# A change to a kernel

A Trainium2 kernel in Tile for eight cores. Each change is traced through the code before it is run; then its result is given, and at the end why.

## The inputs

From the reference program:

~~~python
kernel_name = 'mk_sandwich_d1_jaxref_r2_9a5a61'
~~~

The reference program's inputs, by name, type and shape, before any split over the cores:

~~~text
L0_attn_x: bfloat16 [2, 4096, 512]
L0_attn_w_qkv: bfloat16 [1536, 512]
L0_attn_w_proj: bfloat16 [512, 512]
L0_attn_b_proj: bfloat16 [512]
L0_ffn_Wq: bfloat16 [512, 512]
L0_ffn_Wk: bfloat16 [512, 512]
L0_ffn_Wv: bfloat16 [512, 512]
L0_ffn_Wqa: bfloat16 [512, 64]
L0_ffn_Wqb: bfloat16 [64, 512]
L0_ffn_Wka: bfloat16 [512, 64]
L0_ffn_Wkb: bfloat16 [64, 512]
L0_ffn_Wg1a: bfloat16 [512, 16]
L0_ffn_Wg1b: bfloat16 [16, 512]
L0_ffn_bg1: bfloat16 [512]
L0_ffn_Wg2a: bfloat16 [512, 16]
L0_ffn_Wg2b: bfloat16 [16, 512]
L0_ffn_bg2: bfloat16 [512]
L0_ffn_We: bfloat16 [512, 4]
L0_ffn_Wga: bfloat16 [512, 64]
L0_ffn_Wgb: bfloat16 [64, 512]
L0_ffn_norm_w: bfloat16 [64]
L0_ffn_Wo: bfloat16 [512, 512]
~~~

## The kernel

This version passes the check below. Parts that the changes do not touch are left out, as marked.

~~~python
from concourse import mybir, bass
import concourse.tile as tile
F = mybir.ActivationFunctionType
A = mybir.AluOpType
X = mybir.AxisListType
f32 = mybir.dt.float32
bf = mybir.dt.bfloat16
NCH = 8
P = 128
D = 512
GROUPS = [list(range(8))]
LN_EPS = 1e-5
ATT_EPS = 1.1920928955078125e-07
P_ATT = "L0_attn_"
P_FFN = "L0_ffn_"
def input_shard_spec():
    return {"L0_attn_x": ("core_a", ("core_b", "hbm"), None)}
def kernel(tc, ins, outs):
    nc = tc.nc
    v, s, g, pe, sy = nc.vector, nc.scalar, nc.gpsimd, nc.tensor, nc.sync
    out = outs[0]
    pid = nc.vector.partition_id()
    def order(prev, cur):
        if prev is not None:
            tc.add_manual_dep(
                cur.ins,
                prev.ins.name,
                mybir.DependencyInfo(mybir.DependencyClass.NoSync, mybir.DependencyReason.DATA),
                reason="psum group order",
            )
        return cur
    with tc.sbuf_pool(name="const", bufs=1) as cp, \
# ... lines 33 to 35 left out
        def mm(shape=(P, 512), dt=f32):
            return pm.tile(list(shape), dt, tag="mm", name="mm")
        def pipe(fn, n, lag=1):
            live, i, step = [], 0, 0
            while live or i < n:
                if i < n and step % lag == 0:
                    live.append(fn(i))
                    i += 1
                step += 1
                keep = []
                for t in live:
                    try:
                        next(t)
                        keep.append(t)
                    except StopIteration:
                        pass
                live = keep
        early = tc.sbuf_pool(name="early", bufs=1)
        er = early.__enter__()
        xs = cp.tile([P, NCH, D], bf, name="xs")
        xv = ins["L0_attn_x"][0].rearrange("(c p) d -> p c d", p=P)
        wraw = er.tile([P, 16, D], bf, name="wraw")
        wqkv = ins["L0_attn_w_qkv"].rearrange("(o p) d -> p o d", p=P)
        def xload(i):
            sy.dma_start(out=xs[:, 2 * i:2 * i + 2, :], in_=xv[:, 2 * i:2 * i + 2, :])
        xload(0)
        sy.dma_start(out=wraw[:, 4:8, :], in_=wqkv[:, 4:8, :])
        sy.dma_start(out=wraw[:, 8:12, :], in_=wqkv[:, 8:12, :])
        for i in range(1, 4):
            xload(i)
        sy.dma_start(out=wraw[:, 0:4, :], in_=wqkv[:, 0:4, :])
        sy.dma_start(out=wraw[:, 12:16, :], in_=ins["L0_attn_w_proj"].rearrange("(o p) d -> p o d", p=P))
        def wload(name):
            t = cp.tile([P, 4, D], bf, name="w_" + name)
            sy.dma_start(out=t[:], in_=ins[P_FFN + name].rearrange("(k p) d -> p k d", p=P))
            return t
        wsm = cp.tile([P, 4, 260], bf, name="wsm")
        g.memset(wsm[:], 0.0)
        with nc.allow_non_contiguous_dma(reason="small weights"):
            for nm, c0, w in (("Wqa", 0, 64), ("Wka", 64, 64), ("Wga", 128, 64), ("Wg1a", 192, 16), ("Wg2a", 224, 16), ("We", 256, 4)):
                sy.dma_start(out=wsm[:, :, c0:c0 + w], in_=ins[P_FFN + nm].rearrange("(k p) d -> p k d", p=P))
        wb = cp.tile([P, 5, D], bf, name="wb")
        g.memset(wb[:], 0.0)
        wbq, wbk, wbg, wbz1, wbz2 = [wb[:, i, :] for i in range(5)]
        sy.dma_start(out=wb[0:64, 0, :], in_=ins[P_FFN + "Wqb"][:])
        sy.dma_start(out=wb[64:128, 1, :], in_=ins[P_FFN + "Wkb"][:])
        sy.dma_start(out=wb[0:64, 2, :], in_=ins[P_FFN + "Wgb"][:])
        sy.dma_start(out=wb[64:80, 3, :], in_=ins[P_FFN + "Wg1b"][:])
        sy.dma_start(out=wb[80:81, 3, :], in_=ins[P_FFN + "bg1"][:].unsqueeze(0))
        sy.dma_start(out=wb[96:112, 4, :], in_=ins[P_FFN + "Wg2b"][:])
        sy.dma_start(out=wb[112:113, 4, :], in_=ins[P_FFN + "bg2"][:].unsqueeze(0))
        bpc = cp.tile([P, 4], bf, name="bpc")
        with nc.allow_non_contiguous_dma(reason="bias column"):
            sy.dma_start(out=bpc[:], in_=ins["L0_attn_b_proj"].rearrange("(k p) -> p k", p=P))
        bpr = cp.tile([1, D], bf, name="bpr")
        sy.dma_start(out=bpr[:], in_=ins["L0_attn_b_proj"][:].unsqueeze(0))
        nw = cp.tile([P, 1], bf, name="nw")
        sy.dma_start(out=nw[0:64, :], in_=ins[P_FFN + "norm_w"][:].unsqueeze(1))
        sy.dma_start(out=nw[64:128, :], in_=ins[P_FFN + "norm_w"][:].unsqueeze(1))
        wq = wload("Wq")
        wo = wload("Wo")
        ident = cp.tile([P, P], bf, name="ident")
        lmask = cp.tile([P, P], bf, name="lmask")
        tm = cp.tile([P, P], bf, name="tm")
# ... lines 100 to 109 left out
        indh = cp.tile([P, 2], bf, name="indh")
# ... lines 111 to 113 left out
        bmask = cp.tile([P, 4], bf, name="bmask")
# ... lines 115 to 117 left out
        sel = cp.tile([4, 4, P], bf, name="sel")
        g.memset(sel[:], 1.0)
        g.affine_select(sel[:], sel[:], pattern=[[1, 4], [0, P]], compare_op=A.is_equal, fill=0.0, base=0, channel_multiplier=-1)
        ones1 = cp.tile([1, P], bf, name="ones1")
        g.memset(ones1[:], 1.0)
        onesb = cp.tile([P, P], bf, name="onesb")
        v.memset(onesb[:], 1.0)
        selrow = cp.tile([P, P], bf, name="selrow")
# ... lines 126 to 128 left out
        eps = cp.tile([P, 1], f32, name="eps")
        v.memset(eps[:], LN_EPS)
        hpow = cp.tile([P, 16], f32, name="hpow")
        v.memset(hpow[:, 0:8], -0.5)
        v.memset(hpow[:, 8:16], 0.5)
        mtab = cp.tile([P, 8, 4], f32, name="mtab")
# ... lines 135 to 138 left out
        mk = cp.tile([P, 4], f32, name="mk")
        v.tensor_copy(mk[:], mtab[:].rearrange("p a b -> p (a b)")[:, bass.ds(pid * 4, 4)])
        def rsqrt(dst, var, n, scale=1.0, inv=None, pool=True):
            t = wp.tile([P, 8], f32, tag="rs_t", name="rs_t")
            if pool:
                g.tensor_scalar(t[:, 0:n], var, float(scale), LN_EPS, op0=A.mult, op1=A.add)
                g.tensor_tensor(dst, t[:, 0:n], hpow[:, 0:n], op=A.pow)
                if inv is not None:
                    g.tensor_tensor(inv, t[:, 0:n], hpow[:, 8:8 + n], op=A.pow)
                return
            act(t[:, 0:n], var, F.Ln, bias=eps[:], scale=float(scale))
            act(dst, t[:, 0:n], F.Exp, scale=-0.5)
        def ln_stats(src, rs, pool=True):
            st = wp.tile([P, 6], f32, tag="ln_st", name="ln_st")
            mv = wp.tile([P, 2], f32, tag="ln_mv", name="ln_mv")
            v.bn_stats(st[:], src)
            v.bn_aggr(mv[:], st[:])
            rsqrt(rs, mv[:, 1:2], 1, pool=pool)
            return mv
        jk = er.tile([P, 4, D], bf, name="jk")
        wmean = er.tile([P, 12], f32, name="wmean")
        def centre(blk):
            for o in range(4):
                r = blk * 4 + o
                if o < 3:
                    v.tensor_scalar(jk[:, o, :], wraw[:, r, :], 1.0 / D, 0.0, op0=A.mult, op1=A.add, accum_out=wmean[:, r:r + 1])
                else:
                    s.activation(jk[:, o, :], wraw[:, r, :], F.Copy, scale=1.0 / D, accum_out=wmean[:, r:r + 1])
            for o in range(4):
                r = blk * 4 + o
                v.tensor_scalar(wraw[:, r, :], wraw[:, r, :], wmean[:, r:r + 1], None, op0=A.subtract)
        wT = er.tile([P, 4, 2048], bf, name="wT")
        cnt = [0]
        def evac(o_, i_):
            cnt[0] += 1
            if cnt[0] % 2:
                s.copy(o_, i_)
            else:
                v.tensor_copy(o_, i_)
        def wtrans(blk):
            for i in range(4):
                pt = mm((P, 512), bf)
                for o in range(4):
                    pe.transpose(pt[:, o * P:(o + 1) * P], wraw[:, blk * 4 + o, i * P:(i + 1) * P], ident[:])
                evac(wT[:, i, blk * 512:(blk + 1) * 512], pt[:])
        def transpose4(dst, src):
            pt = mm((P, 4, P), bf)
            for i in range(4):
                pe.transpose(pt[:, i, :], src[:, i * P:(i + 1) * P], ident[:])
            s.copy(dst, pt[:])
        xT = cp.tile([P, 4, NCH * P], bf, name="xT")
        cx0 = pa.tile([P, 2, 256], f32, tag="acc0", name="cx0")
        cx1 = pa.tile([P, 2, 256], f32, tag="acc1", name="cx1")
        cx = [cx0, cx1]
        vx_t = []
        for i in range(4):
            vx = er.tile([P, 4, 129], bf, name=f"vx{i}")
# ... lines 196 to 203 left out
        lgA = cp.tile([P, NCH, 4], f32, name="lgA")
        sdA = cp.tile([P, NCH], f32, name="sdA")
        def l1a(c):
            ts = slice(c * P, (c + 1) * P)
            if c > 1:
                transpose4(xT[:, :, ts], xs[:, c, :])
            st = wp.tile([P, 6], f32, tag="ln_st", name="ln_st")
            mv = wp.tile([P, 2], f32, tag="ln_mv", name="ln_mv")
            rs = wp.tile([P, 1], f32, tag="ln_rs", name="ln_rs")
            v.bn_stats(st[:], xs[:, c, :])
            v.bn_aggr(mv[:], st[:])
            rsqrt(rs[:], mv[:, 1:2], 1, inv=sdA[:, c:c + 1])
            yield
            kp = mm()
            for i in range(4):
                pe.matmul(kp[:], lhsT=xT[:, i, ts], rhs=wT[:, i, 512:1024], start=i == 0, stop=i == 3)
            kk = er.tile([P, D], bf, tag="kk", name="kk", bufs=4)
# ... lines 221 to 231 left out
            for gi in range(4):
                m = pe.matmul(cx[gi // 2][:, gi % 2, 0:129], lhsT=kk[:, gi * P:(gi + 1) * P], rhs=vx[:, gi, :],
                              start=(c == 0 and gi % 2 == 0), stop=(c == NCH - 1), skip_group_check=True)
                prev[gi // 2] = order(prev[gi // 2], m)
            yield
        pipe(l1a, NCH, 1)
        centre(0)
        wtrans(0)
        wtrans(3)
        csend = cp.tile([P, 4, 33], bf, name="csend")
        for b in range(2):
            for q in range(4):
                v.tensor_copy(csend[32 * q:32 * q + 32, 2 * b:2 * b + 2, 0:32], cx[b][32 * q:32 * q + 32, :, 32 * q:32 * q + 32])
            v.tensor_copy(csend[:, 2 * b:2 * b + 2, 32:33], cx[b][:, :, 128:129])
        call = er.tile([P, 8, 132], bf, name="call")
        with tc.collective(replica_groups=GROUPS, shared_outs=[call[:]], sems=1) as cc:
            (recv,) = cc.sems
            inc = cc.remote_dma_broadcast_einops(call[:], csend[:].rearrange("p a b -> p (a b)"), remote_sem=recv, repeat="R p f -> S p R f")
            cc.wait_inc(recv, inc, acquire=[call[:]])
        qT = er.tile([P, 4, NCH * P], bf, name="qT")
        for h in range(2):
            ts = slice(h * 512, (h + 1) * 512)
            for gi in range(4):
                qp = mm()
                for i in range(4):
                    pe.matmul(qp[:], lhsT=wT[:, i, gi * P:(gi + 1) * P], rhs=xT[:, i, ts], start=i == 0, stop=i == 3)
                s.activation(qT[:, gi, ts], qp[:], F.Relu)
        v.tensor_scalar(wq[:], wq[:], 0.125, None, op0=A.mult)
        v.tensor_scalar(wbq, wbq, 0.125, None, op0=A.mult)
        v.tensor_scalar(sdA[:], sdA[:], ATT_EPS, None, op0=A.mult)
        w2p = mm((P, 7, 4))
        for cb in range(4):
            for ob_ in range(4):
                pe.matmul(w2p[:, cb, :], lhsT=wraw[:, 12 + ob_, cb * P:(cb + 1) * P], rhs=wsm[:, ob_, 256:260], start=ob_ == 0, stop=ob_ == 3)
        for i in range(4):
            pe.matmul(w2p[:, 4, :], lhsT=onesb[:], rhs=wsm[:, i, 256:260], start=i == 0, stop=i == 3)
        for i in range(4):
            pe.matmul(w2p[0:1, 5, :], lhsT=bpc[:, i:i + 1], rhs=wsm[:, i, 256:260], start=i == 0, stop=i == 3)
        w2f = cp.tile([P, 4, 4], f32, name="w2f")
        w2 = cp.tile([P, 4, 8], bf, name="w2")
# ... lines 272 to 274 left out
        swe = cp.tile([P, 4], f32, name="swe")
        v.tensor_copy(swe[:], w2p[:, 4, :])
        bwf = cp.tile([1, 4], f32, name="bwf")
        bw = cp.tile([1, 8], bf, name="bw")
        v.tensor_copy(bwf[:], w2p[0:1, 5, :])
        v.tensor_copy(bw[:, 0:4], bwf[:])
        v.tensor_tensor(bw[:, 4:8], bwf[:], bw[:, 0:4], op=A.subtract)
        v.tensor_scalar(wo[:], wo[:], nw[:], None, op0=A.mult)
        csum = cp.tile([P, 132], f32, name="csum")
        half = (pid // 4) * (4 * 132)
        v.tensor_reduce(out=csum[:], in_=call[:].rearrange("p r f -> p (r f)")[:, bass.ds(half, 528)].rearrange("p (r f) -> p f r", r=4), op=A.add, axis=X.X)
        bd = cp.tile([P, 4, 4, 33], bf, name="bd")
        for gi in range(4):
            v.tensor_tensor(bd[:, gi], csum[:].rearrange("p (a b) -> p a b", a=4)[:, gi:gi + 1, :].to_broadcast([P, 4, 33]),
                            bmask[:].unsqueeze(2).to_broadcast([P, 4, 33]), op=A.mult)
        x1 = xs
        x3T = xT
        abs_ = cp.tile([P, 2, NCH * P], bf, name="abs")
        lgB = cp.tile([P, NCH, 8], f32, name="lgB")
        rs2 = cp.tile([P, NCH], f32, name="rs2")
        rs3 = cp.tile([P, NCH], f32, name="rs3")
        nbm = cp.tile([P, NCH], f32, name="nbm")
        sp1, sp2, tabl = [], [], []
        pre = None
        def act(*a_, **k_):
            return order(pre, s.activation(*a_, **k_))
        def resid_ln(pool, dst, yp, res, rs, onpool=True):
            mv = ln_stats(yp[:], rs, onpool)
            nb = wp.tile([P, 1], f32, tag="nb", name="nb")
            v.tensor_scalar(nb[:], mv[:, 0:1], rs, -1.0, op0=A.mult, op1=A.mult)
            yn = pool.tile([P, D], bf, tag="yn", name="yn", bufs=2)
            s.activation(yn[:], yp[:], F.Identity, bias=nb[:], scale=rs)
            g.tensor_tensor(dst, yn[:], res, op=A.add)
            return nb
        def l1b(c):
            ts = slice(c * P, (c + 1) * P)
            at = er.tile([P, D], bf, tag="at", name="at", bufs=4)
            for b in range(2):
                op = mm((P, 8, 33))
                for j in range(2):
                    gi = 2 * b + j
                    pe.matmul(op[:, 4 * j:4 * j + 4, :], lhsT=qT[:, gi, ts], rhs=bd[:, gi].rearrange("p a b -> p (a b)"), start=True, stop=True)
                z = wp.tile([P, 8], f32, tag="z", name="z")
                v.tensor_scalar(z[:], op[:, :, 32], sdA[:, c:c + 1], None, op0=A.add)
                v.reciprocal(z[:], z[:])
                v.tensor_tensor(at[:, b * 256:(b + 1) * 256].rearrange("p (a b) -> p a b", a=8), op[:, :, 0:32],
                                z[:].unsqueeze(2).to_broadcast([P, 8, 32]), op=A.mult)
            yield
            aT = er.tile([P, 4, P], bf, tag="aT", name="aT", bufs=6)
            transpose4(aT[:], at)
            yield
            yp = pa.tile([P, 512], f32, tag=f"acc{c % 2}", name="yp")
            pe.matmul(yp[:], lhsT=ones1[:], rhs=bpr[:], start=True, stop=False)
            for i in range(4):
                pe.matmul(yp[:], lhsT=aT[:, i, :], rhs=wT[:, i, 1536:2048], start=False, stop=i == 3)
            nb = resid_ln(er, x1[:, c, :], yp, xs[:, c, :], rs2[:, c:c + 1])
            yield
            mv = ln_stats(x1[:, c, :], rs3[:, c:c + 1])
            v.tensor_tensor(nbm[:, c:c + 1], nb[:], mv[:, 0:1], op=A.subtract)
            xn = er.tile([P, D], bf, tag="kk", name="xn", bufs=4)
            v.tensor_scalar(xn[:], x1[:, c, :], mv[:, 0:1], rs3[:, c:c + 1], op0=A.subtract, op1=A.mult)
            yield
            transpose4(x3T[:, :, ts], xn)
            yield
            lp = mm((P, 264))
            pv = order(None, pe.matmul(lp[:, 256:264], lhsT=ones1[:], rhs=bw[:], start=True, stop=False, skip_group_check=True))
            for i in range(4):
                pv = order(pv, pe.matmul(lp[:, 256:264], lhsT=aT[:, i, :], rhs=w2[:, i, :], start=False, stop=i == 3, skip_group_check=True))
            for m_ in range(2):
                for i in range(4):
                    pv = order(pv, pe.matmul(lp[:, m_ * P:(m_ + 1) * P], lhsT=wsm[:, i, m_ * P:(m_ + 1) * P], rhs=x3T[:, i, ts], start=False, stop=(i == 3 and m_ == 0), skip_group_check=True))
            pv = order(pv, pe.matmul(lp[:, P:2 * P], lhsT=selrow[:], rhs=onesb[:], start=False, stop=True, skip_group_check=True))
            s.copy(abs_[:, :, ts], lp[:, 0:256].rearrange("p (a b) -> p a b", a=2))
            v.tensor_copy(lgB[:, c, :], lp[:, 256:264])
            yield
            for (lst, w_, nm) in ((sp1, wbz1, "sp1"), (sp2, wbz2, "sp2")):
                zp = mm()
                pe.matmul(zp[:], lhsT=abs_[:, 1, ts], rhs=w_, start=True, stop=True)
                spt = cp.tile([P, D], bf, name=f"{nm}_{c}")
                tabl.append(s.activation(spt[:], zp[:], F.Softplus, scale=-1.0))
                lst.append(spt)
            yield
# ... lines 357 to 361 left out
        dp = late.__enter__()
        f1 = tc.sbuf_pool(name="f1", bufs=1, reuse_waits="tile")
        fp = f1.__enter__()
        wk = fp.tile([P, 4, D], bf, name="wk")
        wv = fp.tile([P, 4, D], bf, name="wv")
        sy.dma_start(out=wk[:], in_=ins[P_FFN + "Wk"].rearrange("(k p) d -> p k d", p=P))
        sy.dma_start(out=wv[:], in_=ins[P_FFN + "Wv"].rearrange("(k p) d -> p k d", p=P))
# ... lines 369 to 371 left out
        lg = cp.tile([P, NCH, 4], f32, name="lg")
# ... lines 373 to 375 left out
        lt_ = cp.tile([P, NCH, 4], f32, name="lt_")
# ... lines 377 to 379 left out
        lmx = cp.tile([P, NCH], f32, name="lmx")
        v.tensor_reduce(out=lmx[:], in_=lg[:], op=A.max, axis=X.X)
        oh = cp.tile([P, NCH, 4], f32, name="oh")
        v.tensor_tensor(oh[:], lg[:], lmx[:].unsqueeze(2).to_broadcast([P, NCH, 4]), op=A.is_equal)
        ld = cp.tile([P, NCH, 4], f32, name="ld")
        v.tensor_tensor(ld[:], lg[:], lmx[:].unsqueeze(2).to_broadcast([P, NCH, 4]), op=A.subtract)
        act(ld[:], ld[:], F.Exp)
        rw = cp.tile([P, NCH], f32, name="rw")
        v.tensor_reduce(out=rw[:], in_=ld[:], op=A.add, axis=X.X)
        v.reciprocal(rw[:], rw[:])
        ohb = cp.tile([P, NCH, 4], bf, name="ohb")
        v.tensor_copy(ohb[:], oh[:])
        rwoh = cp.tile([P, NCH, 4], bf, name="rwoh")
        v.tensor_tensor(rwoh[:], oh[:], rw[:].unsqueeze(2).to_broadcast([P, NCH, 4]), op=A.mult)
        ohh = cp.tile([P, NCH, 4, 2], bf, name="ohh")
        for h in range(2):
            v.tensor_scalar(ohh[:, :, :, h], oh[:], indh[:, h:h + 1], None, op0=A.mult)
        H = cp.tile([P, 20, 17], f32, name="H")
        v.memset(H[:, :, 16:17], 0.0)
        dd = cp.tile([P, 20, NCH], f32, name="dd")
        tme, m2, oTs = [], [], []
        S = dp.tile([P, NCH - 1, 1280], bf, name="S")
        send = dp.tile([P, 1300], bf, name="send")
        kg1T, kg2T, vs, last_exp = [], [], [], [None]
        def ph1(c):
            ts = slice(c * P, (c + 1) * P)
            kp = mm()
            for i in range(4):
                pe.matmul(kp[:], lhsT=x3T[:, i, ts], rhs=wk[:, i, :], start=i == 0, stop=i == 3)
            gm = mm()
            pe.matmul(gm[:], lhsT=tm[:], rhs=sp1[c][:], start=True, stop=True)
            eg = fp.tile([P, D], bf, tag="eg1", name="eg1", bufs=3)
            act(eg[:], gm[:], F.Exp, scale=-1.0)
            kg1 = fp.tile([P, D], bf, tag="kg1", name="kg1", bufs=3)
            v.tensor_tensor(kg1[:], kp[:], eg[:], op=A.mult)
            yield
            tp = mm((4, 2, P), bf)
            pe.transpose(tp[:, 0, :], ohb[:, c, :], ident[:])
            pe.transpose(tp[:, 1, :], rwoh[:, c, :], ident[:])
            oT = dp.tile([4, 2, P], bf, name=f"oT{c}")
# ... lines 420 to 428 left out
            t = dp.tile([P, P], bf, tag="tme", name="tme", bufs=8)
            v.tensor_tensor(t[:], Ep[:, 0, :], tm[:], op=A.mult)
            tme.append(t)
            t = dp.tile([P, P], bf, tag="m2", name="m2", bufs=8)
            v.tensor_tensor(t[:], Ep[:, 1, :], lmask[:], op=A.mult)
            m2.append(t)
            yield
            lp = mm((P, 8, 64))
            pe.matmul(lp[:], lhsT=abT[:, ts], rhs=wbk, start=True, stop=True)
            mx = wp.tile([P, 8], f32, tag="mx", name="mx")
            v.tensor_reduce(out=mx[:], in_=lp[:], op=A.max, axis=X.X)
            ls = fp.tile([P, 8, 64], f32, tag="ls", name="ls", bufs=3)
            v.tensor_tensor(ls[:], lp[:], mx[:].unsqueeze(2).to_broadcast([P, 8, 64]), op=A.subtract)
            e1 = fp.tile([P, 8, 64], bf, tag="e1", name="e1", bufs=3)
            act(e1[:], ls[:], F.Exp)
            sm = wp.tile([P, 8], f32, tag="sm", name="sm")
            v.tensor_reduce(out=sm[:], in_=e1[:], op=A.add, axis=X.X)
            v.reciprocal(sm[:], sm[:])
            v.tensor_scalar(sm[:], sm[:], rw[:, c:c + 1], None, op0=A.mult)
# ... lines 448 to 450 left out
            eg = fp.tile([P, D], bf, tag="eg2", name="eg2", bufs=3)
            last_exp[0] = act(eg[:], gm[:], F.Exp, scale=-1.0)
            kg2u = fp.tile([P, 8, 64], bf, tag="kg2u", name="kg2u", bufs=3)
            v.tensor_tensor(kg2u[:], e1[:], eg[:].rearrange("p (a b) -> p a b", a=8), op=A.mult)
            kg2 = fp.tile([P, D], bf, tag="kg2", name="kg2", bufs=3)
            g.tensor_tensor(kg2[:].rearrange("p (a b) -> p a b", a=8), kg2u[:], sm[:].unsqueeze(2).to_broadcast([P, 8, 64]), op=A.mult)
            yield
            t = dp.tile([P, 4, P], bf, tag="kg1T", name="kg1T", bufs=8)
# ... lines 459 to 461 left out
            for i in range(4):
                pe.matmul(vp[:], lhsT=x3T[:, i, ts], rhs=wv[:, i, :], start=i == 0, stop=i == 3)
            vt = dp.tile([P, D], bf, tag="vt", name="vt", bufs=8)
            s.copy(vt[:], vp[:])
            vs.append(vt)
            vm = fp.tile([P, 8, 4, 64], bf, tag="vm", name="vm", bufs=3)
            for e in range(4):
                v.tensor_scalar(vm[:, :, e, :], vt[:].rearrange("p (a b) -> p a b", a=8), oh[:, c, e:e + 1], None, op0=A.mult)
            yield
            t = dp.tile([P, 4, P], bf, tag="kg2T", name="kg2T", bufs=8)
            transpose4(t[:], kg2)
            kg2T.append(t)
            w0 = pa.tile([P, 512], f32, tag="acc0", name="w0")
            w1 = pa.tile([P, 512], f32, tag="acc1", name="w1")
# ... lines 476 to 497 left out
        cum = cp.tile([P, 16, 20], f32, name="cum")
        v.tensor_reduce(out=cum[:, 15, :], in_=H[:], op=A.add, axis=X.X)
        act(send[:, 1280:1300], cum[:, 15, :], F.Exp)
        f1.__exit__(None, None, None)
        f2 = tc.sbuf_pool(name="f2", bufs=1, reuse_waits="tile")
        fp = f2.__enter__()
        sall = nc.dram_tensor("sall", [8 * P, 1300], bf)
        with tc.collective(replica_groups=GROUPS, shared_outs=[sall[:]], sems=1) as cc:
            (recv,) = cc.sems
            inc = cc.remote_dma_broadcast_einops(sall[:], send[:], remote_sem=recv, repeat="R p f -> S (R p) f")
            cc.wait_inc(recv, inc, acquire=[sall[:]])
        sg, tabl2 = [], []
        for c in range(NCH):
            ts = slice(c * P, (c + 1) * P)
            gp = mm()
            pe.matmul(gp[:], lhsT=smT[:, ts], rhs=wbg, start=True, stop=True)
            t = dp.tile([P, D], bf, tag="sg", name="sg", bufs=8)
            tabl2.append(order(last_exp[0], s.activation(t[:], gp[:], F.Silu)))
# ... lines 516 to 521 left out
        for i in range(1, 15):
            v.tensor_tensor(cum[:, i, :], cum[:, i - 1, :], H[:, :, i], op=A.add)
        pex = cp.tile([P, 15, 20], f32, name="pex")
        act(pex[:], cum[:, 0:15, :], F.Exp)
        spre = []
        spid = sy.partition_id()
        for i in range(3):
            spre.append(fp.tile([P, 1300], bf, tag="ev", name="spre", bufs=4))
            sy.dma_start(out=spre[i][:], in_=sall[bass.ds((spid // 4) * (4 * P) + i * P, P), :])
        Sin = dp.tile([P, 20, 64], f32, name="Sin")
        tS = fp.tile([P, 20, 64], bf, tag="Sp", name="tS", bufs=1)
        dS = cp.tile([P, 20], f32, name="dS")
        def slot(i, a, b):
            return spre[i][:, a:b]
        v.tensor_scalar(Sin[:].rearrange("p a b -> p (a b)"), slot(0, 0, 1280), mk[:, 0:1], None, op0=A.mult)
        for i in (1, 2):
            v.tensor_scalar(dS[:], slot(i, 1280, 1300), -1.0, mk[:, i:i + 1], op0=A.add, op1=A.mult)
            v.tensor_scalar(dS[:], dS[:], 1.0, None, op0=A.add)
            v.tensor_tensor(tS[:], Sin[:], dS[:].unsqueeze(2).to_broadcast([P, 20, 64]), op=A.mult)
            v.scalar_tensor_tensor(Sin[:].rearrange("p a b -> p (a b)"), in0=slot(i, 0, 1280), scalar=mk[:, i:i + 1],
                                   in1=tS[:].rearrange("p a b -> p (a b)"), op0=A.mult, op1=A.add)
        def ph2(c):
            ts = slice(c * P, (c + 1) * P)
            qg = []
            for k, (spt, tmm) in enumerate(((sp1[c], tm), (sp2[c], tme[c]))):
                gT = mm((P, 4, P))
                for pr in range(4):
                    pe.matmul(gT[:, pr, :], lhsT=spt[:, pr * P:(pr + 1) * P], rhs=tmm[:], start=True, stop=True)
                eT = fp.tile([P, 4, P], bf, tag=f"eT{k}", name="eT", bufs=2)
# ... lines 551 to 559 left out
                t = fp.tile([P, 4, P], bf, tag=f"qg{k}", name="qg", bufs=2)
# ... lines 561 to 566 left out
            mkb = fp.tile([P, 4, P], bf, tag="mkb", name="mkb", bufs=2)
            s.copy(mkb[:], Mp[:])
            qm = fp.tile([P, 4, 4, P], bf, tag="qm", name="qm", bufs=2)
# ... lines 570 to 572 left out
            for k, (kT, q_, msk) in enumerate(((kg1T[c], qg[0], lmask), (kg2T[c], qg[1], m2[c]))):
                aps = [mm((P, 4, P)), mm((P, 4, P))]
                for pr in range(4):
                    for par in range(2):
                        o = 64 * par
                        pe.matmul(aps[par][:, pr, :], lhsT=kT[o:o + 64, pr, :], rhs=q_[o:o + 64, pr, :], start=True, stop=True, tile_position=(o, 0))
                for par in range(2):
                    t = fp.tile([P, 4, P], bf, tag=f"am{k}{par}", name="am", bufs=2)
                    v.tensor_tensor(t[:], aps[par][:], msk[:].unsqueeze(1).to_broadcast([P, 4, P]), op=A.mult)
                    am[k][par] = t
            St = fp.tile([P, 20, 64], bf, tag="St", name="St", bufs=2)
            Sp = fp.tile([P, 20, 64], bf, tag="Sp", name="Sp", bufs=1) if c else St
            g.tensor_tensor(Sp[:], Sin[:], pex[:, 2 * c, :].unsqueeze(2).to_broadcast([P, 20, 64]), op=A.mult)
            if c:
                v.tensor_tensor(St[:].rearrange("p a b -> p (a b)"), Sp[:].rearrange("p a b -> p (a b)"), S[:, c - 1, :], op=A.add)
            yield
            ob = fp.tile([P, 4, 2, 64], bf, tag="ob", name="ob", bufs=2)
            ss = wp.tile([P, 4, 2], f32, tag="ss", name="ss")
            if c % 2:
                ops_ = [mm((P, 4, 64)), mm((P, 4, 64))]
            else:
                ops_ = [pa.tile([P, 4, 64], f32, tag=f"acc{par}", name="op") for par in range(2)]
            pv = None
            for pr in range(4):
                for e in range(5):
                    for par in range(2):
                        o = 64 * par
                        lt = qg[0][o:o + 64, pr, :] if e == 4 else qm[o:o + 64, e, pr, :]
                        rt = St[o:o + 64, 16 + pr, :] if e == 4 else St[o:o + 64, pr * 4 + e, :]
                        pv = order(pv, pe.matmul(ops_[par][:, pr, :], lhsT=lt, rhs=rt, start=(pr == 0 and e == 0), stop=False, tile_position=(o, 0), skip_group_check=True))
            for pr in range(4):
                for par in range(2):
                    h = 2 * pr + par
                    for k in range(2):
                        pv = order(pv, pe.matmul(ops_[par][:, pr, :], lhsT=am[k][par][:, pr, :], rhs=vs[c][:, h * 64:h * 64 + 64], start=False, stop=(pr == 3 and k == 1), skip_group_check=True))
            yield
            for par in range(2):
                sq = fp.tile([P, 4, 64], bf, tag="sq", name="sq", bufs=2)
                act(sq[:], ops_[par][:], F.Square)
                v.tensor_reduce(out=ss[:, :, par], in_=sq[:], op=A.add, axis=X.X)
            rr = wp.tile([P, 8], f32, tag="rr", name="rr")
            rsqrt(rr[:], ss[:].rearrange("p a b -> p (a b)"), 8, scale=1.0 / 64, pool=False)
            gs = fp.tile([P, 4, 2, 64], bf, tag="gs", name="gs", bufs=2)
            v.tensor_tensor(gs[:].rearrange("p a b d -> p (a b) d"), sg[c][:].rearrange("p (a d) -> p a d", a=8), rr[:].unsqueeze(2).to_broadcast([P, 8, 64]), op=A.mult)
            for par in range(2):
                v.tensor_tensor(ob[:, :, par, :], ops_[par][:], gs[:, :, par, :], op=A.mult)
            yield
            oTt = fp.tile([P, 4, P], bf, tag="aT", name="oTt", bufs=2)
            transpose4(oTt[:], ob[:].rearrange("p a b d -> p (a b d)"))
            yield
            yp = mm()
            for i in range(4):
                pe.matmul(yp[:], lhsT=oTt[:, i, :], rhs=wo[:, i, :], start=i == 0, stop=i == 3)
            rsF = wp.tile([P, 1], f32, tag="ln_rs", name="rsF")
            resid_ln(fp, xs[:, c, :], yp, x1[:, c, :], rsF[:], onpool=False)
            yield
        pipe(ph2, NCH, 1)
        of = out.rearrange("b t d -> (b t) d").rearrange("(r c p) d -> c p r d", r=8, c=NCH, p=P)
        for js in ((0, 1, 2, 3), (4, 5), (6, 7)):
            ev = {j: fp.tile([P, 8, D], bf, tag="ev", name="ev", bufs=4) for j in js}
            with tc.collective(replica_groups=GROUPS, shared_outs=[ev[j][:] for j in js], sems=len(js)) as cc:
                incs = []
                for k, j in enumerate(js):
                    incs.append(cc.remote_dma_broadcast_einops(ev[j][:], xs[:, j, :], remote_sem=cc.sems[k], repeat="R p f -> S p R f"))
                for k, j in enumerate(js):
                    cc.wait_inc(cc.sems[k], incs[k], acquire=[ev[j][:]])
            for j in js:
                sy.dma_start(out=of[j], in_=ev[j][:])
        f2.__exit__(None, None, None)
        late.__exit__(None, None, None)
~~~

## The check

Each version is built for the chip and then run in the instruction-level simulator with its race detector on. The run must end, and the outputs must be finite and agree with the reference within bounds. A version can fail by a data race, a semaphore race, a deadlock, NaN or inf, wrong values, a read of memory that it has not written, or a refusal by the build. The simulator fills memory that was never written with NaN and refuses most reads of bytes that still belong to an earlier tile. Tile gives a tile its slot at its first write; tiles of one tag take their slots in the order in which the code first writes them, while other ready work may be reordered; a deadlock over slots is found when the kernel is built. The race detector takes semaphore waits and drains, with what follows from them, as order. Queue order serves between TensorE's matmuls and transposes, except in the row-tile case below; on another engine it does not order a compute instruction's write after an earlier compute instruction's read, whatever the distance. It also counts as data races, when nothing orders them, two engines on one PSUM bank and 32-partition quadrant, reads included; two matmuls from different row tiles of one tiling mode into one bank and quadrant; and two Pool instructions in which different Q7 cores both read or both write the same 16 partitions, the cores being counted from each operand's start partition. A wait on an engine's compute instruction covers its earlier compute instructions. Most reads of SBUF or PSUM bytes last written under another tensor's name are refused, padding included.

## Change 1, to the kernel above

~~~diff
--- before.py
+++ after.py
@@ -70,12 +70,12 @@
             sy.dma_start(out=t[:], in_=ins[P_FFN + name].rearrange("(k p) d -> p k d", p=P))
             return t
         wsm = cp.tile([P, 4, 260], bf, name="wsm")
-        g.memset(wsm[:], 0.0)
+        v.memset(wsm[:], 0.0)
         with nc.allow_non_contiguous_dma(reason="small weights"):
             for nm, c0, w in (("Wqa", 0, 64), ("Wka", 64, 64), ("Wga", 128, 64), ("Wg1a", 192, 16), ("Wg2a", 224, 16), ("We", 256, 4)):
                 sy.dma_start(out=wsm[:, :, c0:c0 + w], in_=ins[P_FFN + nm].rearrange("(k p) d -> p k d", p=P))
         wb = cp.tile([P, 5, D], bf, name="wb")
-        g.memset(wb[:], 0.0)
+        v.memset(wb[:], 0.0)
         wbq, wbk, wbg, wbz1, wbz2 = [wb[:, i, :] for i in range(5)]
         sy.dma_start(out=wb[0:64, 0, :], in_=ins[P_FFN + "Wqb"][:])
         sy.dma_start(out=wb[64:128, 1, :], in_=ins[P_FFN + "Wkb"][:])
@@ -139,7 +139,7 @@
         mk = cp.tile([P, 4], f32, name="mk")
         v.tensor_copy(mk[:], mtab[:].rearrange("p a b -> p (a b)")[:, bass.ds(pid * 4, 4)])
         def rsqrt(dst, var, n, scale=1.0, inv=None, pool=True):
-            t = wp.tile([P, 8], f32, tag="rs_t", name="rs_t")
+            t = wp.tile([P, 8], f32, tag="rs_t", name="rs_t", bufs=8)
             if pool:
                 g.tensor_scalar(t[:, 0:n], var, float(scale), LN_EPS, op0=A.mult, op1=A.add)
                 g.tensor_tensor(dst, t[:, 0:n], hpow[:, 0:n], op=A.pow)
@@ -149,8 +149,8 @@
             act(t[:, 0:n], var, F.Ln, bias=eps[:], scale=float(scale))
             act(dst, t[:, 0:n], F.Exp, scale=-0.5)
         def ln_stats(src, rs, pool=True):
-            st = wp.tile([P, 6], f32, tag="ln_st", name="ln_st")
-            mv = wp.tile([P, 2], f32, tag="ln_mv", name="ln_mv")
+            st = wp.tile([P, 6], f32, tag="ln_st", name="ln_st", bufs=8)
+            mv = wp.tile([P, 2], f32, tag="ln_mv", name="ln_mv", bufs=8)
             v.bn_stats(st[:], src)
             v.bn_aggr(mv[:], st[:])
             rsqrt(rs, mv[:, 1:2], 1, pool=pool)
@@ -207,8 +207,8 @@
             ts = slice(c * P, (c + 1) * P)
             if c > 1:
                 transpose4(xT[:, :, ts], xs[:, c, :])
-            st = wp.tile([P, 6], f32, tag="ln_st", name="ln_st")
-            mv = wp.tile([P, 2], f32, tag="ln_mv", name="ln_mv")
+            st = wp.tile([P, 6], f32, tag="ln_st", name="ln_st", bufs=8)
+            mv = wp.tile([P, 2], f32, tag="ln_mv", name="ln_mv", bufs=8)
             rs = wp.tile([P, 1], f32, tag="ln_rs", name="ln_rs")
             v.bn_stats(st[:], xs[:, c, :])
             v.bn_aggr(mv[:], st[:])
@@ -235,30 +235,6 @@
                 prev[gi // 2] = order(prev[gi // 2], m)
             yield
         pipe(l1a, NCH, 1)
-        centre(0)
-        wtrans(0)
-        wtrans(3)
-        csend = cp.tile([P, 4, 33], bf, name="csend")
-        for b in range(2):
-            for q in range(4):
-                v.tensor_copy(csend[32 * q:32 * q + 32, 2 * b:2 * b + 2, 0:32], cx[b][32 * q:32 * q + 32, :, 32 * q:32 * q + 32])
-            v.tensor_copy(csend[:, 2 * b:2 * b + 2, 32:33], cx[b][:, :, 128:129])
-        call = er.tile([P, 8, 132], bf, name="call")
-        with tc.collective(replica_groups=GROUPS, shared_outs=[call[:]], sems=1) as cc:
-            (recv,) = cc.sems
-            inc = cc.remote_dma_broadcast_einops(call[:], csend[:].rearrange("p a b -> p (a b)"), remote_sem=recv, repeat="R p f -> S p R f")
-            cc.wait_inc(recv, inc, acquire=[call[:]])
-        qT = er.tile([P, 4, NCH * P], bf, name="qT")
-        for h in range(2):
-            ts = slice(h * 512, (h + 1) * 512)
-            for gi in range(4):
-                qp = mm()
-                for i in range(4):
-                    pe.matmul(qp[:], lhsT=wT[:, i, gi * P:(gi + 1) * P], rhs=xT[:, i, ts], start=i == 0, stop=i == 3)
-                s.activation(qT[:, gi, ts], qp[:], F.Relu)
-        v.tensor_scalar(wq[:], wq[:], 0.125, None, op0=A.mult)
-        v.tensor_scalar(wbq, wbq, 0.125, None, op0=A.mult)
-        v.tensor_scalar(sdA[:], sdA[:], ATT_EPS, None, op0=A.mult)
         w2p = mm((P, 7, 4))
         for cb in range(4):
             for ob_ in range(4):
@@ -279,14 +255,39 @@
         v.tensor_copy(bwf[:], w2p[0:1, 5, :])
         v.tensor_copy(bw[:, 0:4], bwf[:])
         v.tensor_tensor(bw[:, 4:8], bwf[:], bw[:, 0:4], op=A.subtract)
+        centre(0)
+        wtrans(0)
+        csend = cp.tile([P, 4, 33], bf, name="csend")
+        for b in range(2):
+            for q in range(4):
+                v.tensor_copy(csend[32 * q:32 * q + 32, 2 * b:2 * b + 2, 0:32], cx[b][32 * q:32 * q + 32, :, 32 * q:32 * q + 32])
+            v.tensor_copy(csend[:, 2 * b:2 * b + 2, 32:33], cx[b][:, :, 128:129])
+        call = er.tile([P, 8, 132], bf, name="call")
+        with tc.collective(replica_groups=GROUPS, shared_outs=[call[:]], sems=1) as cc:
+            (recv,) = cc.sems
+            inc = cc.remote_dma_broadcast_einops(call[:], csend[:].rearrange("p a b -> p (a b)"), remote_sem=recv, repeat="R p f -> S p R f")
+            cc.wait_inc(recv, inc, acquire=[call[:]])
+        qT = er.tile([P, 4, NCH * P], bf, name="qT")
+        for h in range(2):
+            ts = slice(h * 512, (h + 1) * 512)
+            for gi in range(4):
+                qp = mm()
+                for i in range(4):
+                    pe.matmul(qp[:], lhsT=wT[:, i, gi * P:(gi + 1) * P], rhs=xT[:, i, ts], start=i == 0, stop=i == 3)
+                s.activation(qT[:, gi, ts], qp[:], F.Relu)
+        wtrans(3)
+        v.tensor_scalar(wq[:], wq[:], 0.125, None, op0=A.mult)
+        v.tensor_scalar(wbq, wbq, 0.125, None, op0=A.mult)
+        v.tensor_scalar(sdA[:], sdA[:], ATT_EPS, None, op0=A.mult)
         v.tensor_scalar(wo[:], wo[:], nw[:], None, op0=A.mult)
-        csum = cp.tile([P, 132], f32, name="csum")
-        half = (pid // 4) * (4 * 132)
-        v.tensor_reduce(out=csum[:], in_=call[:].rearrange("p r f -> p (r f)")[:, bass.ds(half, 528)].rearrange("p (r f) -> p f r", r=4), op=A.add, axis=X.X)
-        bd = cp.tile([P, 4, 4, 33], bf, name="bd")
-        for gi in range(4):
-            v.tensor_tensor(bd[:, gi], csum[:].rearrange("p (a b) -> p a b", a=4)[:, gi:gi + 1, :].to_broadcast([P, 4, 33]),
-                            bmask[:].unsqueeze(2).to_broadcast([P, 4, 33]), op=A.mult)
+        with tc.high_priority():
+            csum = cp.tile([P, 132], f32, name="csum")
+            half = (pid // 4) * (4 * 132)
+            v.tensor_reduce(out=csum[:], in_=call[:].rearrange("p r f -> p (r f)")[:, bass.ds(half, 528)].rearrange("p (r f) -> p f r", r=4), op=A.add, axis=X.X)
+            bd = cp.tile([P, 4, 4, 33], bf, name="bd")
+            for gi in range(4):
+                v.tensor_tensor(bd[:, gi], csum[:].rearrange("p (a b) -> p a b", a=4)[:, gi:gi + 1, :].to_broadcast([P, 4, 33]),
+                                bmask[:].unsqueeze(2).to_broadcast([P, 4, 33]), op=A.mult)
         x1 = xs
         x3T = xT
         abs_ = cp.tile([P, 2, NCH * P], bf, name="abs")
@@ -300,12 +301,13 @@
             return order(pre, s.activation(*a_, **k_))
         def resid_ln(pool, dst, yp, res, rs, onpool=True):
             mv = ln_stats(yp[:], rs, onpool)
-            nb = wp.tile([P, 1], f32, tag="nb", name="nb")
+            yield None
+            nb = wp.tile([P, 1], f32, tag="nb", name="nb", bufs=8)
             v.tensor_scalar(nb[:], mv[:, 0:1], rs, -1.0, op0=A.mult, op1=A.mult)
             yn = pool.tile([P, D], bf, tag="yn", name="yn", bufs=2)
             s.activation(yn[:], yp[:], F.Identity, bias=nb[:], scale=rs)
-            g.tensor_tensor(dst, yn[:], res, op=A.add)
-            return nb
+            v.tensor_tensor(dst, yn[:], res, op=A.add)
+            yield nb
         def l1b(c):
             ts = slice(c * P, (c + 1) * P)
             at = er.tile([P, D], bf, tag="at", name="at", bufs=4)
@@ -320,14 +322,17 @@
                 v.tensor_tensor(at[:, b * 256:(b + 1) * 256].rearrange("p (a b) -> p a b", a=8), op[:, :, 0:32],
                                 z[:].unsqueeze(2).to_broadcast([P, 8, 32]), op=A.mult)
             yield
-            aT = er.tile([P, 4, P], bf, tag="aT", name="aT", bufs=6)
+            aT = er.tile([P, 4, P], bf, tag="aT", name="aT", bufs=8)
             transpose4(aT[:], at)
             yield
             yp = pa.tile([P, 512], f32, tag=f"acc{c % 2}", name="yp")
             pe.matmul(yp[:], lhsT=ones1[:], rhs=bpr[:], start=True, stop=False)
             for i in range(4):
                 pe.matmul(yp[:], lhsT=aT[:, i, :], rhs=wT[:, i, 1536:2048], start=False, stop=i == 3)
-            nb = resid_ln(er, x1[:, c, :], yp, xs[:, c, :], rs2[:, c:c + 1])
+            st_ = resid_ln(er, x1[:, c, :], yp, xs[:, c, :], rs2[:, c:c + 1])
+            next(st_)
+            yield
+            nb = next(st_)
             yield
             mv = ln_stats(x1[:, c, :], rs3[:, c:c + 1])
             v.tensor_tensor(nbm[:, c:c + 1], nb[:], mv[:, 0:1], op=A.subtract)
@@ -399,7 +404,7 @@
         dd = cp.tile([P, 20, NCH], f32, name="dd")
         tme, m2, oTs = [], [], []
         S = dp.tile([P, NCH - 1, 1280], bf, name="S")
-        send = dp.tile([P, 1300], bf, name="send")
+        send = fp.tile([P, 1300], bf, name="send")
         kg1T, kg2T, vs, last_exp = [], [], [], [None]
         def ph1(c):
             ts = slice(c * P, (c + 1) * P)
@@ -410,7 +415,7 @@
             pe.matmul(gm[:], lhsT=tm[:], rhs=sp1[c][:], start=True, stop=True)
             eg = fp.tile([P, D], bf, tag="eg1", name="eg1", bufs=3)
             act(eg[:], gm[:], F.Exp, scale=-1.0)
-            kg1 = fp.tile([P, D], bf, tag="kg1", name="kg1", bufs=3)
+            kg1 = fp.tile([P, D], bf, tag="kg1", name="kg1", bufs=4)
             v.tensor_tensor(kg1[:], kp[:], eg[:], op=A.mult)
             yield
             tp = mm((4, 2, P), bf)
@@ -438,7 +443,9 @@
             mx = wp.tile([P, 8], f32, tag="mx", name="mx")
             v.tensor_reduce(out=mx[:], in_=lp[:], op=A.max, axis=X.X)
             ls = fp.tile([P, 8, 64], f32, tag="ls", name="ls", bufs=3)
-            v.tensor_tensor(ls[:], lp[:], mx[:].unsqueeze(2).to_broadcast([P, 8, 64]), op=A.subtract)
+            s.copy(ls[:], lp[:])
+            g.tensor_tensor(ls[:], ls[:], mx[:].unsqueeze(2).to_broadcast([P, 8, 64]), op=A.subtract)
+            yield
             e1 = fp.tile([P, 8, 64], bf, tag="e1", name="e1", bufs=3)
             act(e1[:], ls[:], F.Exp)
             sm = wp.tile([P, 8], f32, tag="sm", name="sm")
@@ -465,8 +472,11 @@
             s.copy(vt[:], vp[:])
             vs.append(vt)
             vm = fp.tile([P, 8, 4, 64], bf, tag="vm", name="vm", bufs=3)
-            for e in range(4):
-                v.tensor_scalar(vm[:, :, e, :], vt[:].rearrange("p (a b) -> p a b", a=8), oh[:, c, e:e + 1], None, op0=A.mult)
+            v8 = vt[:].rearrange("p (a b) -> p a b", a=8)
+            for e in range(2):
+                v.tensor_scalar(vm[:, :, e, :], v8, oh[:, c, e:e + 1], None, op0=A.mult)
+            act(vm[:, :, 2, :], v8, F.Copy, scale=oh[:, c, 2:3])
+            g.tensor_tensor(vm[:, :, 3, :], v8, ohb[:, c, 3:4].unsqueeze(2).to_broadcast([P, 8, 64]), op=A.mult)
             yield
             t = dp.tile([P, 4, P], bf, tag="kg2T", name="kg2T", bufs=8)
             transpose4(t[:], kg2)
@@ -501,11 +511,12 @@
         f1.__exit__(None, None, None)
         f2 = tc.sbuf_pool(name="f2", bufs=1, reuse_waits="tile")
         fp = f2.__enter__()
-        sall = nc.dram_tensor("sall", [8 * P, 1300], bf)
-        with tc.collective(replica_groups=GROUPS, shared_outs=[sall[:]], sems=1) as cc:
+        evb = fp.tile([P, 4 * 8 * D], bf, name="evb")
+        sall = evb[:, 0:8 * 1300]
+        with tc.collective(replica_groups=GROUPS, shared_outs=[sall], sems=1) as cc:
             (recv,) = cc.sems
-            inc = cc.remote_dma_broadcast_einops(sall[:], send[:], remote_sem=recv, repeat="R p f -> S (R p) f")
-            cc.wait_inc(recv, inc, acquire=[sall[:]])
+            inc = cc.remote_dma_broadcast_einops(sall.rearrange("p (r f) -> p r f", r=8), send[:], remote_sem=recv, repeat="R p f -> S p R f")
+            cc.wait_inc(recv, inc, acquire=[sall])
         sg, tabl2 = [], []
         for c in range(NCH):
             ts = slice(c * P, (c + 1) * P)
@@ -523,23 +534,26 @@
             v.tensor_tensor(cum[:, i, :], cum[:, i - 1, :], H[:, :, i], op=A.add)
         pex = cp.tile([P, 15, 20], f32, name="pex")
         act(pex[:], cum[:, 0:15, :], F.Exp)
-        spre = []
-        spid = sy.partition_id()
-        for i in range(3):
-            spre.append(fp.tile([P, 1300], bf, tag="ev", name="spre", bufs=4))
-            sy.dma_start(out=spre[i][:], in_=sall[bass.ds((spid // 4) * (4 * P) + i * P, P), :])
-        Sin = dp.tile([P, 20, 64], f32, name="Sin")
-        tS = fp.tile([P, 20, 64], bf, tag="Sp", name="tS", bufs=1)
-        dS = cp.tile([P, 20], f32, name="dS")
-        def slot(i, a, b):
-            return spre[i][:, a:b]
-        v.tensor_scalar(Sin[:].rearrange("p a b -> p (a b)"), slot(0, 0, 1280), mk[:, 0:1], None, op0=A.mult)
-        for i in (1, 2):
-            v.tensor_scalar(dS[:], slot(i, 1280, 1300), -1.0, mk[:, i:i + 1], op0=A.add, op1=A.mult)
-            v.tensor_scalar(dS[:], dS[:], 1.0, None, op0=A.add)
-            v.tensor_tensor(tS[:], Sin[:], dS[:].unsqueeze(2).to_broadcast([P, 20, 64]), op=A.mult)
-            v.scalar_tensor_tensor(Sin[:].rearrange("p a b -> p (a b)"), in0=slot(i, 0, 1280), scalar=mk[:, i:i + 1],
-                                   in1=tS[:].rearrange("p a b -> p (a b)"), op0=A.mult, op1=A.add)
+        Sin = dp.tile([P, 20, 64], bf, name="Sin")
+        pidg = nc.gpsimd.partition_id()
+        with tc.high_priority():
+            dS = cp.tile([P, 2, 20], f32, name="dS")
+            wgt = cp.tile([P, 20], f32, name="wgt")
+            uS = [fp.tile([P, 20, 64], bf, tag="St", name="uS", bufs=2) for _ in range(2)]
+            sb = (pid // 4) * (4 * 1300)
+            sbg = (pidg // 4) * (4 * 1300)
+            for i in (1, 2):
+                d = dS[:, i - 1, :]
+                v.tensor_scalar(d, sall[:, bass.ds(sb + (i * 1300 + 1280), 20)], -1.0, mk[:, i:i + 1], op0=A.add, op1=A.mult)
+                v.tensor_scalar(d, d, 1.0, None, op0=A.add)
+            v.tensor_tensor(wgt[:], dS[:, 0, :], dS[:, 1, :], op=A.mult)
+            v.tensor_scalar(wgt[:], wgt[:], mk[:, 0:1], None, op0=A.mult)
+            v.tensor_scalar(dS[:, 1, :], dS[:, 1, :], mk[:, 1:2], None, op0=A.mult)
+            g.tensor_tensor(uS[0][:], sall[:, bass.ds(sbg + 1300, 1280)].rearrange("p (a b) -> p a b", b=64), dS[:, 1, :].unsqueeze(2).to_broadcast([P, 20, 64]), op=A.mult)
+            v.tensor_tensor(uS[1][:], sall[:, bass.ds(sb, 1280)].rearrange("p (a b) -> p a b", b=64), wgt[:].unsqueeze(2).to_broadcast([P, 20, 64]), op=A.mult)
+            v.scalar_tensor_tensor(Sin[:].rearrange("p a b -> p (a b)"), in0=sall[:, bass.ds(sb + 2600, 1280)], scalar=mk[:, 2:3],
+                                   in1=uS[1][:].rearrange("p a b -> p (a b)"), op0=A.mult, op1=A.add)
+            v.tensor_tensor(Sin[:], Sin[:], uS[0][:], op=A.add)
         def ph2(c):
             ts = slice(c * P, (c + 1) * P)
             qg = []
@@ -578,7 +592,11 @@
                         pe.matmul(aps[par][:, pr, :], lhsT=kT[o:o + 64, pr, :], rhs=q_[o:o + 64, pr, :], start=True, stop=True, tile_position=(o, 0))
                 for par in range(2):
                     t = fp.tile([P, 4, P], bf, tag=f"am{k}{par}", name="am", bufs=2)
-                    v.tensor_tensor(t[:], aps[par][:], msk[:].unsqueeze(1).to_broadcast([P, 4, P]), op=A.mult)
+                    src_ = aps[par]
+                    if k == 0:
+                        src_ = fp.tile([P, 4, P], bf, tag="amx", name="amx", bufs=2)
+                        s.copy(src_[:], aps[par][:])
+                    v.tensor_tensor(t[:], src_[:], msk[:].unsqueeze(1).to_broadcast([P, 4, P]), op=A.mult)
                     am[k][par] = t
             St = fp.tile([P, 20, 64], bf, tag="St", name="St", bufs=2)
             Sp = fp.tile([P, 20, 64], bf, tag="Sp", name="Sp", bufs=1) if c else St
@@ -586,12 +604,8 @@
             if c:
                 v.tensor_tensor(St[:].rearrange("p a b -> p (a b)"), Sp[:].rearrange("p a b -> p (a b)"), S[:, c - 1, :], op=A.add)
             yield
-            ob = fp.tile([P, 4, 2, 64], bf, tag="ob", name="ob", bufs=2)
-            ss = wp.tile([P, 4, 2], f32, tag="ss", name="ss")
-            if c % 2:
-                ops_ = [mm((P, 4, 64)), mm((P, 4, 64))]
-            else:
-                ops_ = [pa.tile([P, 4, 64], f32, tag=f"acc{par}", name="op") for par in range(2)]
+            ss = wp.tile([P, 8], f32, tag="ss", name="ss")
+            ops_ = [pa.tile([P, 4, 64], f32, tag=f"acc{par}", name="op") for par in range(2)]
             pv = None
             for pr in range(4):
                 for e in range(5):
@@ -605,38 +619,44 @@
                     h = 2 * pr + par
                     for k in range(2):
                         pv = order(pv, pe.matmul(ops_[par][:, pr, :], lhsT=am[k][par][:, pr, :], rhs=vs[c][:, h * 64:h * 64 + 64], start=False, stop=(pr == 3 and k == 1), skip_group_check=True))
-            yield
+            os_ = fp.tile([P, 4, 2, 64], bf, tag="os", name="os", bufs=2)
             for par in range(2):
-                sq = fp.tile([P, 4, 64], bf, tag="sq", name="sq", bufs=2)
-                act(sq[:], ops_[par][:], F.Square)
-                v.tensor_reduce(out=ss[:, :, par], in_=sq[:], op=A.add, axis=X.X)
+                s.copy(os_[:, :, par, :], ops_[par][:])
+            yield
+            o8 = os_[:].rearrange("p a b d -> p (a b) d")
+            sq = fp.tile([P, 8, 64], bf, tag="sq", name="sq", bufs=1)
+            act(sq[:], o8, F.Square)
+            v.tensor_reduce(out=ss[:], in_=sq[:], op=A.add, axis=X.X)
             rr = wp.tile([P, 8], f32, tag="rr", name="rr")
-            rsqrt(rr[:], ss[:].rearrange("p a b -> p (a b)"), 8, scale=1.0 / 64, pool=False)
-            gs = fp.tile([P, 4, 2, 64], bf, tag="gs", name="gs", bufs=2)
-            v.tensor_tensor(gs[:].rearrange("p a b d -> p (a b) d"), sg[c][:].rearrange("p (a d) -> p a d", a=8), rr[:].unsqueeze(2).to_broadcast([P, 8, 64]), op=A.mult)
-            for par in range(2):
-                v.tensor_tensor(ob[:, :, par, :], ops_[par][:], gs[:, :, par, :], op=A.mult)
+            rsqrt(rr[:], ss[:], 8, scale=1.0 / 64, pool=False)
+            ob = fp.tile([P, 8, 64], bf, tag="ob", name="ob", bufs=2)
+            v.tensor_tensor(ob[:], o8, sg[c][:].rearrange("p (a d) -> p a d", a=8), op=A.mult)
+            g.tensor_tensor(ob[:], ob[:], rr[:].unsqueeze(2).to_broadcast([P, 8, 64]), op=A.mult)
             yield
             oTt = fp.tile([P, 4, P], bf, tag="aT", name="oTt", bufs=2)
-            transpose4(oTt[:], ob[:].rearrange("p a b d -> p (a b d)"))
+            transpose4(oTt[:], ob[:].rearrange("p a d -> p (a d)"))
             yield
             yp = mm()
             for i in range(4):
                 pe.matmul(yp[:], lhsT=oTt[:, i, :], rhs=wo[:, i, :], start=i == 0, stop=i == 3)
-            rsF = wp.tile([P, 1], f32, tag="ln_rs", name="rsF")
-            resid_ln(fp, xs[:, c, :], yp, x1[:, c, :], rsF[:], onpool=False)
+            rsF = wp.tile([P, 1], f32, tag="rsF", name="rsF")
+            st_ = resid_ln(fp, xs[:, c, :], yp, x1[:, c, :], rsF[:], onpool=False)
+            next(st_)
+            yield
+            next(st_)
             yield
         pipe(ph2, NCH, 1)
         of = out.rearrange("b t d -> (b t) d").rearrange("(r c p) d -> c p r d", r=8, c=NCH, p=P)
-        for js in ((0, 1, 2, 3), (4, 5), (6, 7)):
-            ev = {j: fp.tile([P, 8, D], bf, tag="ev", name="ev", bufs=4) for j in js}
-            with tc.collective(replica_groups=GROUPS, shared_outs=[ev[j][:] for j in js], sems=len(js)) as cc:
+        evs = [evb[:, i * 8 * D:(i + 1) * 8 * D] for i in range(4)]
+        for js, st_ in (((0, 1), "a"), ((2, 3), "b"), ((4, 5), "a"), ((6, 7), "b")):
+            ev = {j: evs[j % 4] for j in js}
+            with tc.collective(replica_groups=GROUPS, shared_outs=[ev[j] for j in js], sems=len(js), stream=st_) as cc:
                 incs = []
                 for k, j in enumerate(js):
-                    incs.append(cc.remote_dma_broadcast_einops(ev[j][:], xs[:, j, :], remote_sem=cc.sems[k], repeat="R p f -> S p R f"))
+                    incs.append(cc.remote_dma_broadcast_einops(ev[j].rearrange("p (r f) -> p r f", r=8), xs[:, j, :], remote_sem=cc.sems[k], repeat="R p f -> S p R f"))
                 for k, j in enumerate(js):
-                    cc.wait_inc(cc.sems[k], incs[k], acquire=[ev[j][:]])
+                    cc.wait_inc(cc.sems[k], incs[k], acquire=[ev[j]])
             for j in js:
-                sy.dma_start(out=of[j], in_=ev[j][:])
+                sy.dma_start(out=of[j], in_=ev[j].rearrange("p (r f) -> p r f", r=8))
         f2.__exit__(None, None, None)
         late.__exit__(None, None, None)
~~~

### Trace

1. Hunks in order.
 - `wsm` and `wb` memsets move from `g` to `v`.
 - `rs_t`, `ln_st`, `ln_mv` and `nb` get `bufs=8`.
 - The `w2p` block moves ahead of `centre(0)`. `wtrans(3)` moves after `qT`. `csum`/`bd` go under `tc.high_priority()`.
 - `resid_ln` becomes a two-step generator, and its residual add moves to `v`. `aT` goes to 8 buffers.
 - `send` moves from `dp` to `fp`. `kg1` goes to 4 buffers.
 - `ls` is made by `s.copy` plus a Pool subtract, with a new `yield`. `vm` is split over `v`, `s` and `g`.
 - `sall` becomes columns 0:10400 of a new `evb` in f2, in SBUF.
 - The `Sin` recurrence is rewritten over `dS`, `wgt` and `uS`, and `Sin` becomes bf16.
 - ph2 gains `amx`, `os` and a two-step residual. `ops_` always uses acc0/acc1.
 - The output collectives become four, on streams "a" and "b", into quarters of `evb`.

2. Memsets. `wsm` and `wb` are SBUF tiles, which VectorE may write. The weight DMAs follow as tracked writes to the same tiles, so Tile orders them. Closed.

3. Does moving `w2p` read changed weights? It reads `wraw[:, 12 + ob_, ...]`, rows 12..15. `centre(0)` rewrites rows 0..3 only, and `wtrans(3)` only reads rows 12..15. `wT[:, i, 1536:2048]` is written by `wtrans(3)` before its first reader in l1b. `sdA` is still scaled before l1b. These hold.

4. `resid_ln` in l1b. Stage 3 of chunk c runs at step c+3: it writes `yp` in acc{c%2} and calls the first `next(st_)`. Stage 4 at step c+4 does `nb = next(st_)` and reads `yp`. Chunk c+2 takes the same tag at step c+5, after that read. For c=0 the steps are 3 and 4, with chunk 2 at step 5; for c=5 they are 8 and 9, with chunk 7 at step 10. `aT` is read again at `lp`, five steps after its write; eight chunks have eight slots. The in-place add has `dst` and `res` on the same elements of `xs`. No cycle arises.

5. `kg1`. The new `yield` moves the `kg1T` read from stage 5 to stage 6. Chunk 0 writes at step 1 and reads at step 6, and again in the `wd` matmul at step 7. `pipe` appends chunk 4 at step 5. Four slots hold chunks 0..3, and chunk 4's first write comes before those reads in code order, but other ready work may be reordered, so the reads can still go ahead of the write. No cycle shows; chunks 3 and 7 meet the same way.

6. The `ls` path. `s.copy(ls[:], lp[:])` reads PSUM on ScalarE. The Pool subtract has `ls` and `mx`, both SBUF, so the Trainium skill's PSUM page, under which GpSimd cannot touch PSUM, is respected. The `vm` Pool operand is `vt` with `ohb`, also SBUF. All four `e` planes of `vm` are still written. The Copy activation takes a per-partition scale, an operand that the skill's ScalarE page allows. Legal.

7. `Sin`. Old: ((s0·m0)·d1 + s1·m1)·d2 + s2·m2. New: `wgt` = d1·d2·m0 is taken before `dS[:, 1, :]` becomes d2·m1; then s0·wgt + s2·m2 + s1·d2·m1. The algebra agrees. The largest column end is 5200 + 2600 + 1300 = 9100, below 10400. The two `uS` tiles take both slots of tag `St`, are last read by the `Sin` instructions, and only then does ph2(0) need a slot. bf16 adds rounding of a few parts in a thousand, small beside the bf16 data already used.

8. ph2. `ops_` in acc0/acc1 is written and copied to `os_` within one stage, so chunk c+1 follows those copies. `os`, with two slots, is read one step later; `sq` dies in its stage. For c=7, `rsF` is written in one step and read in the next. In `ob`, the `v` product is followed by a Pool product in place, a tracked dependency. These close.

9. Output collectives. Quarter j%4 holds 4096 elements. j=4 overwrites quarter 0, which is read by the store `of[0]`; `shared_outs` names that region, as `ev` did earlier when its slots were reused. `sall` spans quarters 0..2, and its readers feed `Sin`, which precedes every final `xs`. The separate streams touch separate quarters. No fault is visible.

10. `send`. The new line is `send = fp.tile([P, 1300], bf, name="send")`. At that point `fp = f1.__enter__()` is in force, so `send` belongs to f1. The printed write is `act(send[:, 1280:1300], cum[:, 15, :], F.Exp)`. Then come `f1.__exit__(None, None, None)`, f2's entry and `evb`. Only afterwards does `cc.remote_dma_broadcast_einops(sall..., send[:], ...)` read `send`. Does any line before the exit copy it out? No printed line does, and the broadcast itself names `send[:]`. The read is therefore of a tile whose pool is closed.

11. What can take those bytes? f2 opens where f1 closed, with `reuse_waits="tile"`. Its first tile is `evb`, 4·8·512·2 = 32768 bytes per partition. f1 declares `wk` (4096) and `wv` (4096) and then, apart from left-out lines 369-371, 373-375 and 377-379, `send` (2600). Laid out by declaration, `send` lies near byte 8192, inside `evb`. Laid out by first write, it may follow the ph1 tags: `eg1` 3072, `kg1` 4096, `ls` 6144, `e1` 3072, `eg2` 3072, `kg2u` 3072, `kg2` 3072 and `vm` 12288, which with `wk` and `wv` make 46080. It would then lie past `evb`, under later ph2 tiles. Its first write is in left-out lines 476-497 or is the printed `act`, so the address is not certain.

12. Consequence of an overlap. A tile's release depends on all its accessors, and the broadcast is one accessor of `send`. The same broadcast fills `evb` on every core, so `evb` must own its bytes beforehand. `evb` waits for the release of `send`, which waits for the broadcast, which waits for `evb`: a cycle over slots, found at build. If the release instead covered only accesses before the exit, `evb` would be granted early, and incoming rows could land on `send` unread: a stale read or a race. Earlier, `send` lived in `dp`, open until `late.__exit__`, and `sall` lived in DRAM; both protections go in this diff.

13. Without an overlap with `evb`, a late release could still be honoured: ph2 tiles over `send` would wait for the broadcast's read, which does not depend on them. That leaves a passing path, unless a closed pool's tile is refused outright; the Trainium skill does not say.

14. Weighing. Steps 2 to 9 show no fault. Step 10 is a certain use after pool exit; its form depends on layout. The cycle between `send` and `evb` is forecast as met first, at build. A stale read ranks second, and a refusal of the closed tile third.

Verdict before the run: it deadlocks (chance of passing: 35 in 100).

### Result

The version deadlocked.

~~~text
concourse.bass_interp.DeadlockException: Deadlock detected!
Core 0, ins I-2295, BassTilePoolBoundary (release boundary of pool f1) from kernel.py::511 deadlocked waiting for instruction I-2302, InstRemoteDMABroadcastHostgenTriggerAnt from kernel.py::518 to complete in instruction I-2295
Core 0, ins I-2295, BassTilePoolBoundary (release boundary of pool f1) from kernel.py::511 deadlocked waiting for instruction I-4234, BassTileRelease from test.py::544 to start in instruction I-2295
Core 0, ins I-2296, BassTilePoolBoundary (alloc boundary of pool f2) from kernel.py::513 deadlocked waiting for instruction I-2295, BassTilePoolBoundary (release boundary of pool f1) from kernel.py::511 to start in instruction I-2296
Core 0, ins I-2300, InstRemoteDMABroadcastHostgenTriggerAnt from kernel.py::516 deadlocked waiting for instruction I-2296, BassTilePoolBoundary (alloc boundary of pool f2) from kernel.py::513 to complete in instruction I-2300
Core 0, ins I-2302, InstRemoteDMABroadcastHostgenTriggerAnt from kernel.py::518 deadlocked waiting for instruction I-2296, BassTilePoolBoundary (alloc boundary of pool f2) from kernel.py::513 to complete in instruction I-2302
Core 0, ins I-2302, InstRemoteDMABroadcastHostgenTriggerAnt from kernel.py::518 deadlocked waiting for instruction I-2300, InstRemoteDMABroadcastHostgenTriggerAnt from kernel.py::516 to complete in instruction I-2302
Core 0, ins I-2303, InstRemoteWaitInc from kernel.py::519 deadlocked waiting for instruction I-2302, InstRemoteDMABroadcastHostgenTriggerAnt from kernel.py::518 to complete in instruction I-2303
Core 0, ins I-2303, InstRemoteWaitInc from kernel.py::519 deadlocked waiting for instruction I-2296, BassTilePoolBoundary (alloc boundary of pool f2) from kernel.py::51
~~~

## Trying a fix

Steps 10 and 12 found the fault. I-2295, f1's release boundary, waits for broadcast I-2302, which reads `send`; I-2302 waits for I-2296, f2's alloc boundary, which waits for I-2295. `send` needs a pool open past the broadcast: `dp`. The message is cut after I-2303.

~~~diff
--- before.py
+++ after.py
@@ -405,5 +405,5 @@
         tme, m2, oTs = [], [], []
         S = dp.tile([P, NCH - 1, 1280], bf, name="S")
-        send = fp.tile([P, 1300], bf, name="send")
+        send = dp.tile([P, 1300], bf, name="send")
         kg1T, kg2T, vs, last_exp = [], [], [], [None]
         def ph1(c):
~~~

`dp` stays open until `late.__exit__`, so f1's release no longer needs the broadcast. `send` puts 2600 bytes per partition back in `dp`; `Sin` in bf16 gives back 2560, `amx` adds 2048, and the small `wp` tiles add some, so space should be near the old total. The main risk is a second fault hidden so far, in the streams over `evb` or the PSUM slots of ph2, where `yp` now lives across a yield. Chance of passing: 73 in 100.

The patched version passed the check.

The run confirms that the one moved tile closed the cycle and that neither risk the forecast names, in the streams over `evb` or in the PSUM slots, made the check fail; the patched version was not run on a chip. It shows only that the tiles fitted, not the margin. The patch cures the fault. It gives up one line of the change: `send` again holds 2600 bytes per partition until `late.__exit__`. No other printed f1 tile is read after the exit.

## Why change 1 failed

The rule comes from the message: a pool's release boundary waits for the accesses to its tiles, and the alloc boundary of the next pool on its bytes waits for that release boundary. An access to one of its tiles that comes after the exit and needs a tile of that next pool therefore closes a cycle. Before the change, `send` lay in `dp` and `sall` was DRAM, so neither end of the broadcast tied f1 to f2. The build stops on this cycle, so nothing reaches a chip.

The trace in hindsight. Steps 10 and 12 decided it: the late read of `send`, and the broadcast that both reads `send` and fills `evb`.

Step 12 puts the link in the wrong place: "`evb` waits for the release of `send`" and "a cycle over slots". The message shows f2's alloc boundary waiting for f1's release boundary, pool against pool.

Step 13 is false: "Without an overlap with `evb`, a late release could still be honoured". f2's alloc boundary waits for the whole of f1, so with this broadcast no placement of `send` inside f1 passes. Step 14's "its form depends on layout" falls with it.

Step 11's byte sums (46080 recounts correctly) are therefore beside the point; its placement rested on left-out lines. The deadlock settles the doubts about a stale read and a refusal of the closed tile: neither is met. The patched version passes with the places of steps 2 to 9 unchanged.

To carry over. When a tile is moved into another pool, look for accesses to it, a broadcast included, that come after that pool's exit. One that needs a tile of the pool opened next on its bytes, directly or through what it waits for, closes the cycle.
